# A change to a kernel

A Trainium2 kernel in Tile. Each change is traced through the code before it is run; then its result is given, and at the end why.

## The inputs

The reference program's inputs, by name, type and shape:

~~~text
x: float32 [1250, 1024]
src: int32 [40000]
dst: int32 [40000]
L0_gnn_W: float32 [1024, 1024]
L0_gnn_b: float32 [1024]
L0_ffn_Wq: float32 [16, 1024, 64]
L0_ffn_Wk: float32 [16, 1024, 64]
L0_ffn_Wv: float32 [16, 8, 1024, 64]
L0_ffn_Wo: float32 [16, 8, 64, 1024]
L0_ffn_Wsel_v: float32 [16, 8, 1024]
L0_ffn_Wsel_o: float32 [16, 8, 1024]
L0_ffn_ln1_g: float32 [1024]
L0_ffn_ln1_b: float32 [1024]
L0_ffn_ln2_g: float32 [1024]
L0_ffn_ln2_b: float32 [1024]
L0_ffn_W1: float32 [1024, 512]
L0_ffn_b1: float32 [512]
L0_ffn_W2: float32 [512, 1024]
L0_ffn_b2: float32 [1024]
~~~

## The kernel

This version passes the check below. Parts that the changes do not touch are left out, as marked.

~~~python
# ... lines 1 to 4 stand in the diff
from concourse import bass_isa, mybir
from concourse._compat import with_exitstack
from concourse.masks import make_identity
F32 = mybir.dt.float32
F32R = mybir.dt.float32r
F16 = mybir.dt.float16
BF16 = mybir.dt.bfloat16
I32 = mybir.dt.int32
AF = mybir.ActivationFunctionType
ALU = mybir.AluOpType
AX = mybir.AxisListType
PSUM = bass.MemoryType.PSUM
DRAM = bass.MemoryType.DRAM
N = 1250
E = 40000
D = 1024
H = 16
HD = 64
NX = 8
# ... lines 24 to 26 left out
P = 128
NT = 10
KT = 125
NZ = 4
CUT = NZ * KT
ND = D // P
# ... lines 33 to 48 stand in the diff
        lo, hi = (E * b / NT for b in (t, t + 1))
        more = [5.5 * (E * (b / NT) * (1 - b / NT)) ** 0.5 for b in (t, t + 1)]
        first = max(0, int((lo - more[0]) // P))
        last = min(NG - 1, int((hi + more[1]) // P))
        for g in range(first, last + 1):
            tiles[g].append(t)
    return tiles
@with_exitstack
def gnn_ffn_kernel(
# ... lines 58 to 75 left out
    b2: bass.AP,
    cos: bass.AP,
    sin: bass.AP,
    out: bass.AP,
):
    nc = tc.nc
    dram = ctx.enter_context(tc.tile_pool(name="dram", bufs=1, space=DRAM))
# ... lines 83 to 89 stand in the diff
    g_d = dram.tile([P, N], F32, name="g_d")
    big_d = [dram.tile([KT, N], F32, name=f"big_d{t}") for t in range(NT)]
    base = ctx.enter_context(tc.tile_pool(name="base", bufs=1))
    small = ctx.enter_context(tc.tile_pool(name="small", bufs=4))
    ident = base.tile([P, P], F32, name="ident")
    make_identity(nc, ident)
    eps = base.tile([P, 1], F32, name="eps")
    nc.vector.memset(eps, EPS)
    gate_v = base.tile([P, NT, P], F32, name="gate_v")
    raws = ctx.enter_context(tc.tile_pool(name="raws", bufs=2))
    ring = [(ctx.enter_context(tc.tile_pool(name="ring0", bufs=2)), 2)]
    turn = [0]
    def weights(block, lo_engine=None):
        k = turn[0]
        turn[0] = (k + 1) % sum(n for _, n in ring)
        for pool, n in ring:
            if k < n:
                break
            k -= n
        raw = raws.tile([P, D], F32, name="w_raw")
        nc.sync.dma_start(raw, block)
        hi = pool.tile([P, D], F32R, name="w_hi")
        nc.scalar.copy(hi, raw)
        lo = pool.tile([P, D], F32R, name="w_lo")
        (lo_engine or nc.gpsimd).tensor_tensor(lo, raw, hi.bitcast(F32), ALU.subtract)
        return hi, lo
    def grow(pool, n):
        ring.append((pool, n))
        turn[0] = 0
    def dot(p, lhs, rhs, start, stop):
# ... lines 120 to 136 stand in the diff
            for k in range(4):
                d0 = (4 * half + k) * P
                nc.tensor.transpose(p[:, k, :], y[:, d0 : d0 + P], ident[:KT, :KT])
            to = (slice(None), slice(4 * half, 4 * half + 4), slice(c0, c0 + KT))
            nc.scalar.copy(hi[to], p)
            nc.vector.tensor_tensor(lo[to], p, hi[to].bitcast(F32), ALU.subtract)
    def broadcast_row(pool, row, name):
        b = pool.tile([P, D], F32, name=name)
        nc.sync.dma_start(b, bass.AP(tensor=row.tensor, offset=row.offset, ap=[[0, P], [1, D]]))
        return b
    with ExitStack() as gctx:
        gpool = gctx.enter_context(tc.tile_pool(name="gpool", bufs=1))
        stream = gctx.enter_context(tc.tile_pool(name="stream", bufs=2))
# ... lines 150 to 175 stand in the diff
                        nc.sync.dma_start(ei[full : full + 1, :rest], node[full * ES :][None, :])
                    nc.sync.dma_start(ei[:full], node[: full * ES].rearrange("(s e) -> s e", e=ES))
                    nc.vector.tensor_copy(ef, ei)
# ... lines 179 to 190 stand in the diff
                    nc.vector.scalar_tensor_tensor(rcol, over, -float(FW), row if k == 1 else rcol,
# ... lines 192 to 203 stand in the diff
                b2r = bpool.tile([64, D], F32R, name="b2r")
                nc.scalar.copy(b2r, both)
                nc.vector.tensor_tensor(b2r[32:], both[32:], b2r[32:].bitcast(F32), ALU.subtract)
                ones2 = bpool.tile([64, P], F32, name="ones2")
# ... lines 208 to 237 stand in the diff
                    xt = xpool.tile([P, D], F32, name="xt")
# ... lines 239 to 278 stand in the diff
            for t in range(NT):
                for c in range(NT):
                    nc.tensor.matmul(pd[:, t : t + 1], lhsT=at16[:, c, KT * t : KT * (t + 1)], rhs=ones16[:KT],
                                     start=(c == 0), stop=(c == NT - 1))
            deg = bpool.tile([KT, NT], F32, name="deg")
            nc.vector.tensor_copy(deg, pd)
            nc.scalar.activation(ds[:KT], deg, AF.Sqrt)
# ... lines 286 to 294 left out
            nc.vector.tensor_scalar(bad, pt, float(E + N), None, op0=ALU.not_equal)
            nc.vector.tensor_copy(bad_i, bad)
        flag = nc.values_load(bad_i[0:1, 0:1], min_val=0, max_val=1)
        with tc.If(flag > 0):
            with tc.tile_pool(name="fpool", bufs=1) as fb, \
                    tc.tile_pool(name="fps", bufs=1, space=PSUM) as ps:
                ones_f = fb.tile([P, 1], F32, name="ones_f")
# ... lines 302 to 309 stand in the diff
                    nc.gpsimd.memset(cnt, 0.0)
                    nc.vector.tensor_copy(cnt[:, KT * t : KT * (t + 1)], ident[:KT, :KT])
                    with tc.For_i(0, SC) as s:
                        pa = ps.tile([KT, 3 * 512], F32, name="pa")
                        for g in range(G):
                            is_c = fb.tile([P, KT], F16, name="f_c", bufs=2)
                            nc.vector.tensor_scalar(is_c, iota[:, KT * t : KT * (t + 1)],
                                                    col3[:, bass.ds(s, 1), g], None, op0=ALU.is_equal)
                            is_r = fb.tile([P, N], F16, name="f_r", bufs=2)
# ... lines 319 to 337 left out
                nc.scalar.activation(ds[:KT], pd, AF.Sqrt)
                nc.vector.reciprocal(ds[:KT], ds[:KT])
                for t in range(NT):
                    p = ps.tile([KT, D], F32, name="fpx")
                    for c in range(NT):
# ... lines 343 to 350 stand in the diff
                                             start=(c == 0), stop=(c == NT - 1))
                    xt = fb.tile([KT, D], F32, name="fxt")
                    nc.sync.dma_start(xt, x[KT * t : KT * (t + 1), :])
                    nc.vector.scalar_tensor_tensor(xt, p, ds[:KT, t : t + 1], xt, op0=ALU.mult, op1=ALU.add)
# ... lines 355 to 439 stand in the diff
        nc.sync.dma_start(sin_s, sin)
        scale = tab.tile([P, 1], F32, name="scale")
        nc.vector.memset(scale[:HD], HD**-0.5)
# ... lines 443 to 471 stand in the diff
            nc.gpsimd.dma_start(kq, kq_d[h].bitcast(F32R))
            v2 = pool.tile([KT, NT, P], F32R, name="v2")
            nc.gpsimd.dma_start(v2, v_d[h].bitcast(F32R))
            for c in range(NQ):
                c0 = min(QB * c, N - QW)
                att = pool.tile([KT, NT, QW], F32, name="att", bufs=2)
# ... lines 478 to 485 left out
                part = pool.tile([KT, QW], F32, name="part")
# ... lines 487 to 491 left out
                hi = pool.tile([KT, NT, QW], F32R, name="att_hi")
                nc.scalar.copy(hi, att)
                part = pool.tile([KT, QW], F32, name="part")
# ... lines 495 to 497 left out
                lo = pool.tile([KT, NT, QW], F32R, name="att_lo")
# ... lines 499 to 501 left out
                p = psum.tile([P, QW], F32, name="po", bufs=1)
                for k in range(NT):
                    for part in (hi, lo):
                        nc.tensor.matmul(p, lhsT=v2[:, k, :], rhs=part[:, k, :],
                                         start=(k == 0 and part is hi), stop=(k == NT - 1 and part is lo))
                o = pool.tile([HD, QW], F32, name="o", bufs=2)
                nc.scalar.copy(o, p[HD:])
                nc.vector.tensor_tensor(o, p[:HD], o, ALU.add)
                nc.vector.reciprocal(total[:HD], total[:HD])
                nc.vector.tensor_tensor(o, o, total[:HD], ALU.mult)
                j, h2 = divmod(h, 2)
# ... lines 513 to 525 stand in the diff
            for t in range(NT):
                p = bank([KT, 512])
                for d in range(ND):
                    dot(p, z_of(t, d), [part[:, 512 * (d % 2) : 512 * (d % 2 + 1)] for part in w[d // 2]],
                        d == 0, d == ND - 1)
                gate = gate_v[:KT, t, NX * h : NX * (h + 1)]
                ve = pool.tile([KT, NX, HD], F32, name="ve")
                nc.vector.tensor_tensor(ve, p.rearrange("p (e k) -> p e k", e=NX),
                                        gate[:, :, None].to_broadcast([KT, NX, HD]), ALU.mult)
                v = pool.tile([KT, HD], F32, name="v")
                nc.vector.tensor_reduce(v, ve.rearrange("p e k -> p k e"), AX.X, ALU.add)
                v2 = pool.tile([KT, P], F32R, name="v2o")
                nc.scalar.copy(v2[:, :HD], v)
# ... lines 539 to 552 stand in the diff
                w = [weights(wo[j, 4 * half_e + i]) for i in range(4)]
                for c in range(NQ):
                    o = pool.tile([P, QB], F32, name="oc", bufs=2)
                    nc.sync.dma_start(o, o_d[j][:, QB * c : QB * (c + 1)])
                    gb = pool.tile([P, 4, QB], F32, name="gb", bufs=2)
                    for h2 in range(2):
                        r = NX * (2 * j + h2) + 4 * half_e
                        g = g_d[r : r + 4, QB * c : QB * (c + 1)]
                        nc.sync.dma_start(gb[HD * h2 : HD * (h2 + 1)],
                                          bass.AP(tensor=g.tensor, offset=g.offset, ap=[[0, HD], [N, 4], [1, QB]]))
                    for i in range(2):
                        mine = slice(KT * i, KT * (i + 1))
                        nc.vector.tensor_tensor(gb[:, :, mine], gb[:, :, mine],
                                                o[:, None, mine].to_broadcast([P, 4, KT]), ALU.mult)
                        hi = pool.tile([P, 4, KT], F32R, name="go_hi", bufs=2)
                        nc.scalar.copy(hi, gb[:, :, mine])
                        lo = pool.tile([P, 4, KT], F32R, name="go_lo", bufs=2)
                        nc.vector.tensor_tensor(lo, gb[:, :, mine], hi.bitcast(F32), ALU.subtract)
                        t = 2 * c + i
                        for half in range(2):
                            cols = slice(512 * half, 512 * half + 512)
                            p = bank([KT, 512])
                            for e in range(4):
                                dot(p, [part[:, e, :] for part in (hi, lo)], [part[:, cols] for part in w[e]],
# ... lines 577 to 640 stand in the diff
    ang = inv[:, None] * np.arange(N, dtype=np.float32)[None, :]
    cos = np.ones((2, HD, N), np.float32)
    sin = np.zeros((2, HD, N), np.float32)
    for a in range(2):
        cos[:, a * half : (a + 1) * half] = np.cos(ang)
        sin[:, a * half : (a + 1) * half] = np.sin(ang) * np.float32(2 * a - 1)
# ... lines 647 to 678 left out
def program(arrays):
    import concourse.bacc as bacc
    nc = bacc.Bacc("TRN2", target_bir_lowering=False, num_devices=1)
    args = [
        nc.dram_tensor(f"in_{name}", a.shape, mybir.dt.from_np(a.dtype), kind="ExternalInput").ap()
        for name, a in arrays.items()
    ]
    args.append(nc.dram_tensor("out_0", (N, D), F32, kind="ExternalOutput").ap())
# ... lines 687 to 694 left out
~~~

## The check

Each version is built for the chip and then run in the instruction-level simulator with its race detector on. The run must end, and the outputs must be finite and agree with the reference within bounds. A version can fail by a data race, a semaphore race, a deadlock, NaN or inf, wrong values, a read of memory that it has not written, or a refusal by the build. The simulator fills memory that was never written with NaN and refuses most reads of bytes that still belong to an earlier tile. Tile gives a tile its slot at its first write; tiles of one tag take their slots in the order in which the code first writes them, while other ready work may be reordered; a deadlock over slots is found when the kernel is built.

## Change 1, to the kernel above

~~~diff
--- before.py
+++ after.py
@@ -1,4 +1,5 @@
 from contextlib import ExitStack
+from itertools import islice
 import numpy as np
 import concourse.bass as bass
 import concourse.tile as tile
@@ -33,16 +34,16 @@
 NP = H // 2
 NF = F // P
 QW = 256
+IN_A = 45
 QB = 250
 NQ = N // QB
 ES = 1024
 SC = -(-E // ES)
 G = ES // P
 NG = -(-E // P)
-NFIELD = 5
-FW = N // NFIELD
-BITS = 5
-LIMIT = float(2 ** (24 - BITS * (NFIELD - 1)))
+NFIELD = 8
+FW = -(-N // NFIELD)
+BITS = 24 // NFIELD
 def cover():
     tiles = [[] for _ in range(NG)]
     for t in range(NT):
@@ -83,7 +84,6 @@
     xres_d = [dram.tile([KT, D], F32, name=f"xres_d{t}") for t in range(NT)]
     x1_d = [dram.tile([KT, D], F32, name=f"x1_d{t}") for t in range(NT)]
     z_d = [dram.tile([KT, D], F32, name=f"z_d{t}") for t in range(NT)]
-    h_d = [dram.tile([KT, D], F32, name=f"h_d{t}") for t in range(NT)]
     kq_d = [dram.tile([P, 3, N], F32, name=f"kq_d{h}") for h in range(H)]
     v_d = [dram.tile([KT, NT, P], F32, name=f"v_d{h}") for h in range(H)]
     o_d = [dram.tile([P, N], F32, name=f"o_d{j}") for j in range(NP)]
@@ -120,17 +120,24 @@
         nc.tensor.matmul(p, lhsT=lhs[0], rhs=rhs[0], start=start, stop=False)
         nc.tensor.matmul(p, lhsT=lhs[0], rhs=rhs[1], start=False, stop=False)
         nc.tensor.matmul(p, lhsT=lhs[1], rhs=rhs[0], start=False, stop=stop)
-    def normalize(out, x):
-        st = small.tile([P, 2, 6], F32, name="st")
+    def moments(x, tag):
+        st = small.tile([P, 2, 6], F32, name="st" + tag)
         for k in range(2):
             nc.vector.bn_stats(st[:KT, k, :], x[:, 512 * k : 512 * k + 512])
-        mv = small.tile([P, 2], F32, name="mv")
+        mv = small.tile([P, 2], F32, name="mv" + tag)
         nc.vector.bn_aggr(mv[:KT], st[:KT])
-        sd = small.tile([P, 1], F32, name="sd")
+        sd = small.tile([P, 1], F32, name="sd" + tag)
         nc.scalar.activation(sd[:KT], mv[:KT, 1:2], AF.Sqrt, bias=eps[:KT])
-        rs = small.tile([P, 1], F32, name="rs")
+        rs = small.tile([P, 1], F32, name="rs" + tag)
         nc.vector.reciprocal(rs[:KT], sd[:KT])
-        nc.vector.tensor_scalar(out, x, mv[:KT, 0:1], rs[:KT], op0=ALU.subtract, op1=ALU.mult)
+        return mv[:KT, 0:1], rs[:KT]
+    def normalize(out, x, tag):
+        mean, rs = moments(x, tag)
+        nc.vector.tensor_scalar(out, x, mean, rs, op0=ALU.subtract, op1=ALU.mult)
+    def affine(out, x, scale, shift, tag):
+        mean, rs = moments(x, tag)
+        nc.vector.scalar_tensor_tensor(out, x, mean, scale, op0=ALU.subtract, op1=ALU.mult)
+        nc.vector.scalar_tensor_tensor(out, out, rs, shift, op0=ALU.mult, op1=ALU.add)
     def transposed(hi, lo, c0, y, psum_tile):
         for half in range(2):
             p = psum_tile([P, 4, KT])
@@ -150,26 +157,27 @@
         at16 = gpool.tile([KT, NT, N], BF16, name="at16")
         ds = gpool.tile([P, NT], F32, name="ds")
         bad_i = gpool.tile([1, 1], I32, name="bad_i")
+        raw_ctx = gctx.enter_context(ExitStack())
+        rawp = raw_ctx.enter_context(tc.tile_pool(name="rawp", bufs=1, side="right"))
+        h_raw = [rawp.tile([KT, D], F32, name=f"h_raw{c}") for c in range(NT)]
         ends = {}
         e_ctx = gctx.enter_context(ExitStack())
         epool = e_ctx.enter_context(tc.tile_pool(name="epool", bufs=1))
         for name in ("c", "r"):
-            ends[name] = epool.tile([P, SC * G], F32, name="et" + name)
+            ends[name] = epool.tile([P, SC * G + NT], F32, name="et" + name)
         iota = epool.tile([P, N], F16, name="iota")
         nc.gpsimd.iota(iota, pattern=[[1, N]], base=0, channel_multiplier=0,
                        allow_small_or_imprecise_dtypes=True)
-        for t in range(NT):
-            nc.scalar.dma_start(xres_d[t], x[KT * t : KT * (t + 1), :])
         with ExitStack() as bctx:
             ps = bctx.enter_context(tc.tile_pool(name="bps", bufs=1, space=PSUM))
-            xpool = bctx.enter_context(tc.tile_pool(name="xpool", bufs=3))
+            xpool = bctx.enter_context(tc.tile_pool(name="xpool", bufs=2))
             bpool = bctx.enter_context(tc.tile_pool(name="bpool", bufs=1))
             with tc.tile_pool(name="ring1t", bufs=6) as r1:
                 grow(r1, 6)
                 full = E // ES
                 rest = E - full * ES
                 for name, node in (("c", dst), ("r", src)):
-                    ef = xpool.tile([P, ES], F32, name="xt")[:SC]
+                    ef = bpool.tile([P, ES], F32, name="ef")[:SC]
                     ei = ef.bitcast(I32)
                     if rest:
                         nc.gpsimd.memset(ei, -1)
@@ -179,12 +187,14 @@
                     p = ps.tile([P, G, SC], F32, name="pe", tag="tr", bufs=1)
                     for g in range(G):
                         nc.tensor.transpose(p[:, g, :], ef[:, g * P : (g + 1) * P], ident[:SC, :SC])
-                    nc.vector.tensor_copy(ends[name].rearrange("p (s g) -> p s g", g=G),
+                    nc.vector.tensor_copy(ends[name][:, : SC * G].rearrange("p (s g) -> p s g", g=G),
                                           p.rearrange("p g s -> p s g"))
+                    nc.gpsimd.iota(ends[name][:, SC * G :], pattern=[[KT, NT]], base=0, channel_multiplier=1,
+                                   allow_small_or_imprecise_dtypes=True)
                 col, row = ends["c"], ends["r"]
-                rcol = bpool.tile([P, SC * G], F32, name="rcol")
-                rval = bpool.tile([P, SC * G], F32, name="rval")
-                over = bpool.tile([P, SC * G], F32, name="over")
+                rcol = bpool.tile([P, SC * G + NT], F32, name="rcol")
+                rval = bpool.tile([P, SC * G + NT], F32, name="rval")
+                over = bpool.tile([P, SC * G + NT], F32, name="over")
                 nc.vector.memset(rval, 1.0)
                 for k in range(1, NFIELD):
                     nc.vector.tensor_scalar(over, row, float(FW * k), None, op0=ALU.is_ge)
@@ -192,12 +202,15 @@
                                                    op0=ALU.mult, op1=ALU.add)
                     step = float(2 ** (BITS * k) - 2 ** (BITS * (k - 1)))
                     nc.vector.scalar_tensor_tensor(rval, over, step, rval, op0=ALU.mult, op1=ALU.add)
-                own = bpool.tile([P, 2], F32, name="own")
-                nc.gpsimd.iota(own, pattern=[[KT, 2]], base=0, channel_multiplier=1,
-                               allow_small_or_imprecise_dtypes=True)
+                neg_rcol = over
+                nc.vector.tensor_scalar_mul(neg_rcol, rcol, -1.0)
+                neg_rval = bpool.tile([P, SC * G + NT], F32, name="neg_rval")
+                nc.vector.tensor_scalar_mul(neg_rval, rval, -1.0)
                 ident16 = bpool.tile([P, P], BF16, name="ident16")
                 nc.vector.tensor_copy(ident16, ident)
-                both = bpool.tile([64, D], F32, name="both")
+                ones16 = bpool.tile([P, 1], BF16, name="ones16")
+                nc.vector.memset(ones16, 1.0)
+                both = bpool.tile([P, ES], F32, name="both", tag="ef")[:64, :D]
                 nc.gpsimd.memset(both, 0.0)
                 for k in (0, 32):
                     nc.sync.dma_start(both[k : k + 1], gnn_b)
@@ -208,30 +221,46 @@
                 nc.vector.memset(ones2, 1.0)
                 ones2r = bpool.tile([64, P], F32R, name="ones2r")
                 nc.vector.tensor_copy(ones2r, ones2)
-                packed = bpool.tile([KT, NT, FW], F32, name="packed")
                 tiles = cover()
                 open_ = {}
+                peak = bpool.tile([KT, NT], F32, name="peak")
+                def one_hot(g, n, on_act):
+                    is_r = bpool.tile([P, FW], BF16, name="is_r", bufs=6)
+                    if on_act:
+                        away = bpool.tile([P, FW], F16, name="away", bufs=2)
+                        nc.scalar.activation(away[:n], iota[:n, :FW], AF.Abs, bias=neg_rcol[:n, g : g + 1])
+                        nc.scalar.activation(is_r[:n], away[:n], AF.Relu, bias=rval[:n, g : g + 1],
+                                             scale=neg_rval[:n, g : g + 1])
+                    else:
+                        nc.vector.tensor_scalar(is_r[:n], iota[:n, :FW], rcol[:n, g : g + 1], rval[:n, g : g + 1],
+                                                op0=ALU.is_equal, op1=ALU.mult)
+                    return is_r[:n]
                 def count(g):
                     into = tiles[g]
                     t0, n = into[0], len(into)
                     is_c = bpool.tile([P, 2 * KT], BF16, name="is_c", bufs=6)
                     nc.vector.tensor_scalar(is_c[:, : KT * n], iota[:, KT * t0 : KT * (t0 + n)],
                                             col[:, g : g + 1], None, op0=ALU.is_equal)
-                    is_r = bpool.tile([P, FW], BF16, name="is_r", bufs=6)
-                    nc.vector.tensor_scalar(is_r, iota[:, :FW], rcol[:, g : g + 1], rval[:, g : g + 1],
-                                            op0=ALU.is_equal, op1=ALU.mult)
+                    is_r = one_hot(g, P, g % 3 == 2)
                     for i, t in enumerate(into):
                         if t not in open_:
                             open_[t] = ps.tile([KT, FW], F32, name="pk", bufs=3)
                         nc.tensor.matmul(open_[t], lhsT=is_c[:, KT * i : KT * (i + 1)], rhs=is_r,
                                          start=(g == 0 or t not in tiles[g - 1]), stop=False)
                         if g == NG - 1 or t not in tiles[g + 1]:
-                            self_r = bpool.tile([P, FW], BF16, name="is_r", bufs=6)
-                            nc.vector.tensor_scalar(self_r[:KT], iota[:KT, :FW], own[:KT, t % 2 : t % 2 + 1],
-                                                    float(2 ** (BITS * (t // 2))), op0=ALU.is_equal, op1=ALU.mult)
-                            nc.tensor.matmul(open_[t], lhsT=ident16[:KT, :KT], rhs=self_r[:KT],
-                                             start=False, stop=True)
-                            nc.scalar.copy(packed[:, t, :], open_.pop(t))
+                            unpack(t)
+                def unpack(t):
+                    packed = open_.pop(t)
+                    nc.tensor.matmul(packed, lhsT=ident16[:KT, :KT], rhs=one_hot(SC * G + t, KT, False),
+                                     start=False, stop=True)
+                    packed_i = bpool.tile([KT, FW], I32, name="packed_i", bufs=2)
+                    nc.scalar.copy(packed_i, packed)
+                    nc.vector.tensor_reduce(peak[:, t : t + 1], packed_i, AX.X, ALU.max)
+                    fields = bpool.tile([KT, NFIELD, FW], I32, name="fields")
+                    for k in range(NFIELD):
+                        nc.vector.tensor_scalar(fields[:, k, :], packed_i, BITS * k, 2**BITS - 1,
+                                                op0=ALU.logical_shift_right, op1=ALU.bitwise_and)
+                    nc.scalar.copy(at16[:, t, :], fields.rearrange("p k c -> p (k c)")[:, :N])
                 ws = []
                 done = 0
                 for t in range(NT):
@@ -239,40 +268,30 @@
                     nc.sync.dma_start(xt[:KT], x[KT * t : KT * (t + 1), :])
                     if t == 0:
                         for d in range(ND):
-                            ws.append(weights(gnn_wt[d]))
+                            ws.append(weights(gnn_wt[d], nc.vector if d < 3 else nc.gpsimd))
                     y = stream.tile([P, D], F32, name="y")
-                    normalize(y[:KT], xt[:KT])
-                    yh = xpool.tile([P, ND, KT], F32R, name="yh", bufs=2)
-                    yl = xpool.tile([P, ND, KT], F32R, name="yl", bufs=2)
+                    normalize(y[:KT], xt[:KT], "l")
+                    yh = xpool.tile([P, ND, KT], F32R, name="yh")
+                    yl = xpool.tile([P, ND, KT], F32R, name="yl")
                     transposed(yh, yl, 0, y[:KT], lambda shape: ps.tile(shape, F32, name="tr2", bufs=2))
-                    hrow = stream.tile([KT, D], F32, name="hrow")
+                    pp = [ps.tile([KT, 512], F32, name="mm", bufs=2) for _ in range(2)]
                     for half in range(2):
-                        cols = slice(512 * half, 512 * half + 512)
-                        p = ps.tile([KT, 512], F32, name="mm", bufs=2)
-                        nc.tensor.matmul(p, lhsT=ones2r[:, :KT], rhs=b2r[:, cols], start=True, stop=False)
-                        for d in range(ND):
-                            dot(p, (yh[:, d, :], yl[:, d, :]), [w[:, cols] for w in ws[d]], False, d == ND - 1)
-                        nc.scalar.copy(hrow[:, cols], p)
-                    nc.sync.dma_start(h_d[t], hrow)
+                        nc.tensor.matmul(pp[half], lhsT=ones2r[:, :KT], rhs=b2r[:, 512 * half : 512 * half + 512],
+                                         start=True, stop=False)
+                    for d in range(ND):
+                        for half in range(2):
+                            dot(pp[half], (yh[:, d, :], yl[:, d, :]),
+                                [w[:, 512 * half : 512 * half + 512] for w in ws[d]], False, d == ND - 1)
+                    for half in range(2):
+                        nc.scalar.copy(h_raw[t][:, 512 * half : 512 * half + 512], pp[half])
                     upto = min(NG, -(-NG * (t + 1) // (NT - 1)))
                     for g in range(done, upto):
                         count(g)
                     done = upto
                 del ring[1:]
                 turn[0] = 0
-            packed_i = packed.bitcast(I32)
-            peak = bpool.tile([KT, 2], F32, name="peak")
-            for half in range(2):
-                some = slice(5 * half, 5 * half + 5)
-                nc.vector.tensor_reduce(peak[:, half : half + 1], packed[:, some, :], AX.XY, ALU.max)
-                nc.vector.tensor_copy(packed_i[:, some, :], packed[:, some, :])
-                for k in range(NFIELD):
-                    field = bpool.tile([KT, 5, FW], I32, name="field")
-                    nc.vector.tensor_scalar(field, packed_i[:, some, :], BITS * k, 2**BITS - 1,
-                                            op0=ALU.logical_shift_right, op1=ALU.bitwise_and)
-                    nc.scalar.copy(at16[:, some, FW * k : FW * (k + 1)], field)
-            ones16 = bpool.tile([P, 1], BF16, name="ones16")
-            nc.vector.memset(ones16, 1.0)
+            for t in range(NT):
+                nc.scalar.dma_start(xres_d[t], x[KT * t : KT * (t + 1), :])
             ones_c = bpool.tile([P, 1], F32, name="ones_c")
             nc.vector.memset(ones_c, 1.0)
             pd = ps.tile([KT, NT], F32, name="pd", tag="tr", bufs=1)
@@ -302,8 +321,8 @@
                 nc.vector.memset(ones_f, 1.0)
                 total = fb.tile([KT, N], F32, name="total")
                 nc.vector.memset(total, 0.0)
-                col3 = ends["c"].rearrange("p (s g) -> p s g", g=G)
-                row3 = ends["r"].rearrange("p (s g) -> p s g", g=G)
+                col3 = ends["c"][:, : SC * G].rearrange("p (s g) -> p s g", g=G)
+                row3 = ends["r"][:, : SC * G].rearrange("p (s g) -> p s g", g=G)
                 chunks = [(c, min(512, N - c)) for c in range(0, N, 512)]
                 for t in range(NT):
                     cnt = fb.tile([KT, N], F32, name="cnt")
@@ -343,8 +362,7 @@
                         bt = fb.tile([KT, KT], F32, name="bt", bufs=2)
                         nc.sync.dma_start(bt, big_d[c][:, KT * t : KT * (t + 1)])
                         hs = fb.tile([KT, D], F32, name="hs", bufs=2)
-                        nc.sync.dma_start(hs, h_d[c])
-                        nc.vector.tensor_scalar_mul(hs, hs, ds[:KT, c : c + 1])
+                        nc.vector.tensor_scalar_mul(hs, h_raw[c], ds[:KT, c : c + 1])
                         for half in range(2):
                             cols = slice(512 * half, 512 * half + 512)
                             nc.tensor.matmul(p[:, cols], lhsT=bt, rhs=hs[:, cols],
@@ -355,85 +373,102 @@
                     nc.sync.dma_start(xres_d[t], xt)
         e_ctx.close()
         psum = ctx.enter_context(tc.tile_pool(name="psum", bufs=1, space=PSUM))
-        def bank(shape, name="mm"):
-            return psum.tile(shape, F32, name=name, tag="mm", bufs=5)
+        def bank(shape):
+            return psum.tile(shape, F32, name="mm", tag="mm", bufs=5)
+        def side_bank(shape):
+            return psum.tile(shape, F32, name="s", tag="s", bufs=2)
         hpool = gctx.enter_context(tc.tile_pool(name="hpool", bufs=1))
         h_hi = [hpool.tile([KT, D], F32R, name=f"h_hi{c}") for c in range(NT)]
         h_lo = [hpool.tile([KT, D], F32R, name=f"h_lo{c}") for c in range(NT)]
-        for c in range(NT):
-            h = stream.tile([KT, D], F32, name="hrow")
-            nc.sync.dma_start(h, h_d[c])
-            nc.scalar.mul(h_hi[c], h, ds[:KT, c : c + 1])
-            nc.vector.scalar_tensor_tensor(h_lo[c], h, ds[:KT, c : c + 1], h_hi[c].bitcast(F32),
-                                           op0=ALU.mult, op1=ALU.subtract)
+        def sums(ts):
+            ats, pps = [], []
+            for t in ts:
+                at = hpool.tile([KT, NT, KT], F32R, name="at", bufs=2)
+                (nc.vector.tensor_copy if t == 0 else nc.scalar.copy)(at, at16[:, :, KT * t : KT * (t + 1)])
+                ats.append(at)
+                pps.append([bank([KT, 512]) for _ in range(2)])
+            for c in range(NT):
+                if ts[0] == 0:
+                    nc.scalar.mul(h_hi[c], h_raw[c], ds[:KT, c : c + 1])
+                    nc.vector.scalar_tensor_tensor(h_lo[c], h_raw[c], ds[:KT, c : c + 1], h_hi[c].bitcast(F32),
+                                                   op0=ALU.mult, op1=ALU.subtract)
+                for at, pp in zip(ats, pps):
+                    for part in (h_hi, h_lo):
+                        for half in range(2):
+                            nc.tensor.matmul(pp[half], lhsT=at[:, c, :],
+                                             rhs=part[c][:, 512 * half : 512 * half + 512],
+                                             start=(c == 0 and part is h_hi), stop=(c == NT - 1 and part is h_lo))
+            zs = []
+            for t, pp in zip(ts, pps):
+                x1 = stream.tile([P, D], F32, name="y")
+                nc.sync.dma_start(x1[:KT], xres_d[t])
+                for half in range(2):
+                    cols = slice(512 * half, 512 * half + 512)
+                    nc.vector.scalar_tensor_tensor(x1[:KT, cols], pp[half], ds[:KT, t : t + 1], x1[:KT, cols],
+                                                   op0=ALU.mult, op1=ALU.add)
+                z = hpool.tile([P, D], F32, name="z", bufs=2)
+                normalize(z[:KT], x1[:KT], "g")
+                nc.sync.dma_start(z_d[t], z[:KT])
+                nc.sync.dma_start(x1_d[t], x1[:KT])
+                zs.append(z)
+            return zs
+        zs = sums([0, 1])
+        raw_ctx.close()
         z_ctx = ctx.enter_context(ExitStack())
         zpool = z_ctx.enter_context(tc.tile_pool(name="zpool", bufs=1, side="right"))
         zT = [[zpool.tile([P, ND, CUT], F32R, name=f"zT0{k}") for k in range(2)]]
-        for t in range(NT):
-            at = hpool.tile([KT, NT, KT], F32R, name="at", bufs=2)
-            nc.scalar.copy(at, at16[:, :, KT * t : KT * (t + 1)])
-            x1 = stream.tile([P, D], F32, name="y")
-            nc.sync.dma_start(x1[:KT], xres_d[t])
-            pp = [bank([KT, 512]) for _ in range(2)]
-            for c in range(NT):
-                for part in (h_hi, h_lo):
-                    for half in range(2):
-                        nc.tensor.matmul(pp[half], lhsT=at[:, c, :], rhs=part[c][:, 512 * half : 512 * half + 512],
-                                         start=(c == 0 and part is h_hi), stop=(c == NT - 1 and part is h_lo))
-            for half in range(2):
-                cols = slice(512 * half, 512 * half + 512)
-                nc.vector.scalar_tensor_tensor(x1[:KT, cols], pp[half], ds[:KT, t : t + 1], x1[:KT, cols],
-                                               op0=ALU.mult, op1=ALU.add)
-            z = hpool.tile([P, D], F32, name="z", bufs=2)
-            normalize(z[:KT], x1[:KT])
-            nc.sync.dma_start(x1_d[t], x1[:KT])
-            nc.sync.dma_start(z_d[t], z[:KT])
-            if t < NZ:
-                transposed(zT[0][0], zT[0][1], KT * t, z[:KT], bank)
+        for t in range(2, NT):
+            new = sums([t])
+            if t - 2 < NZ:
+                transposed(zT[0][0], zT[0][1], KT * (t - 2), zs.pop(0)[:KT], side_bank)
+                zs += new
     grow(ctx.enter_context(tc.tile_pool(name="ring1", bufs=3)), 3)
     zpool2 = z_ctx.enter_context(tc.tile_pool(name="zpool2", bufs=1, side="right"))
     zT.append([zpool2.tile([P, ND, N - CUT], F32R, name=f"zT1{k}") for k in range(2)])
     def z_of(t, d):
         k = t if t < NZ else t - NZ
         return [part[:, d, KT * k : KT * (k + 1)] for part in zT[t >= NZ]]
-    with tc.tile_pool(name="gatep", bufs=1) as wpool, tc.tile_pool(name="gatet", bufs=2) as tmp:
+    def rest_of_z(pool):
+        for t in range(NZ, NT):
+            z = pool.tile([KT, D], F32, name="zb")
+            nc.sync.dma_start(z, z_d[t])
+            transposed(zT[1][0], zT[1][1], KT * (t - NZ), z, side_bank)
+            yield
+    def gates(wpool, tmp):
         first_wins = wpool.tile([P, NX], F32, name="first_wins")
         nc.gpsimd.iota(first_wins, pattern=[[-1, NX]], base=NX, channel_multiplier=0,
                        allow_small_or_imprecise_dtypes=True)
         gT = wpool.tile([P, N], F32, name="gT")
         sel = [weights(wsel[k]) for k in range(2)]
+        wide = [KT, 2 * H, NX]
+        order = first_wins[:KT, None, :].to_broadcast(wide)
+        def pick(chosen, v, m):
+            nc.vector.tensor_reduce(m, v, AX.X, ALU.max)
+            nc.vector.tensor_tensor(chosen, v, m[:, :, None].to_broadcast(wide), ALU.is_equal)
+            nc.vector.tensor_tensor(chosen, chosen, order, ALU.mult)
+            nc.vector.tensor_reduce(m, chosen, AX.X, ALU.max)
+            nc.vector.tensor_tensor(chosen, chosen, m[:, :, None].to_broadcast(wide), ALU.is_equal)
         for t in range(NT):
-            if t >= NZ:
-                z = tmp.tile([KT, D], F32, name="zb")
-                nc.sync.dma_start(z, z_d[t])
-                transposed(zT[1][0], zT[1][1], KT * (t - NZ), z, bank)
-            p = bank([KT, 2 * P])
+            p = side_bank([KT, 2 * P])
             for d in range(ND):
                 w = [part[:, 2 * P * (d % 4) : 2 * P * (d % 4 + 1)] for part in sel[d // 4]]
                 dot(p, z_of(t, d), w, d == 0, d == ND - 1)
             s, a, b, c = (tmp.tile([KT, 2 * H, NX], F32, name=k) for k in ("s", "a", "b", "chosen"))
             m = tmp.tile([KT, 2 * H], F32, name="m")
-            wide = [KT, 2 * H, NX]
-            order = first_wins[:KT, None, :].to_broadcast(wide)
             nc.scalar.activation(s.rearrange("p h e -> p (h e)"), p, AF.Sigmoid)
-            def pick(chosen, v):
-                nc.vector.tensor_reduce(m, v, AX.X, ALU.max)
-                nc.vector.tensor_tensor(chosen, v, m[:, :, None].to_broadcast(wide), ALU.is_equal)
-                nc.vector.tensor_tensor(chosen, chosen, order, ALU.mult)
-                nc.vector.tensor_reduce(m, chosen, AX.X, ALU.max)
-                nc.vector.tensor_tensor(chosen, chosen, m[:, :, None].to_broadcast(wide), ALU.is_equal)
-            pick(c, s)
+            pick(c, s, m)
             nc.vector.scalar_tensor_tensor(a, c, -2.0, s, op0=ALU.mult, op1=ALU.add)
-            pick(b, a)
+            pick(b, a, m)
             nc.vector.tensor_tensor(c, c, b, ALU.add)
             nc.vector.tensor_tensor(gate_v[:KT, t, :].rearrange("p (h e) -> p h e", h=H), s[:, :H, :], c[:, :H, :],
                                     ALU.mult)
             nc.vector.tensor_tensor(a[:, H:, :], s[:, H:, :], c[:, H:, :], ALU.mult)
-            pg = bank([P, KT])
+            pg = psum.tile([P, KT], F32, name="po", bufs=1)
             nc.tensor.transpose(pg, a[:, H:, :].rearrange("p h e -> p (h e)"), ident[:KT, :KT])
             nc.scalar.copy(gT[:, KT * t : KT * (t + 1)], pg)
+            yield
         nc.sync.dma_start(g_d, gT)
-    with tc.tile_pool(name="qktab", bufs=1) as tab, tc.tile_pool(name="qkwork", bufs=2) as work:
+    def queries_keys(tab, work):
         cos_s = tab.tile([P, N], F32, name="cos_s")
         nc.sync.dma_start(cos_s, cos)
         sin_s = tab.tile([P, N], F32, name="sin_s")
@@ -443,29 +478,47 @@
         nc.vector.memset(scale[HD:], 1.0)
         turn16 = [(i + NROT // 2) % NROT for i in range(NROT)]
         chunks = [(0, 0, CUT), (1, 0, 376), (1, 376, N - CUT - 376)]
-        for h in range(H):
-            w = weights(wqk[h])
-            hi = work.tile([P, N], F32R, name="qk_hi")
-            lo = work.tile([P, N], F32R, name="qk_lo")
-            for part2, c0, n in chunks:
-                p = bank([P, n])
-                for d in range(ND):
-                    dot(p, [part[:, P * d : P * (d + 1)] for part in w],
-                        [part[:, d, c0 : c0 + n] for part in zT[part2]], d == 0, d == ND - 1)
-                at_ = slice(CUT * part2 + c0, CUT * part2 + c0 + n)
-                raw = work.tile([P, CUT], F32, name="raw")[:, :n]
-                nc.scalar.mul(raw, p, scale)
-                turned = work.tile([P, CUT], F32, name="turned")[:, :n]
-                nc.vector.stream_shuffle(turned, raw, turn16)
-                nc.vector.tensor_tensor(turned, turned, sin_s[:, at_], ALU.mult)
-                nc.vector.tensor_tensor(raw, raw, cos_s[:, at_], ALU.mult)
-                nc.vector.tensor_tensor(raw, raw, turned, ALU.add)
-                nc.scalar.copy(hi[:, at_], raw)
-                nc.gpsimd.tensor_tensor(lo[:, at_], raw, hi[:, at_].bitcast(F32), ALU.subtract)
-            for k, part in enumerate((hi.bitcast(F32), lo.bitcast(F32))):
-                nc.sync.dma_start(kq_d[h][HD * k : HD * (k + 1), 0, :], part[HD:])
-                for half in range(2):
-                    nc.sync.dma_start(kq_d[h][HD * half : HD * (half + 1), 1 + k, :], part[:HD])
+        pieces = [(h, k) for h in range(H) for k in range(3)]
+        pieces[:6] = [(0, 0), (1, 0), (0, 1), (0, 2), (1, 1), (1, 2)]
+        heads = {}
+        for h, k in pieces:
+            if h not in heads:
+                heads[h] = (weights(wqk[h]), work.tile([P, N], F32R, name="qk_hi"),
+                            work.tile([P, N], F32R, name="qk_lo"))
+            w, hi, lo = heads[h]
+            part2, c0, n = chunks[k]
+            p = bank([P, n])
+            for d in range(ND):
+                dot(p, [part[:, P * d : P * (d + 1)] for part in w],
+                    [part[:, d, c0 : c0 + n] for part in zT[part2]], d == 0, d == ND - 1)
+            at_ = slice(CUT * part2 + c0, CUT * part2 + c0 + n)
+            raw = work.tile([P, CUT], F32, name="raw")[:, :n]
+            nc.scalar.mul(raw, p, scale)
+            turned = work.tile([P, CUT], F32, name="turned")[:, :n]
+            nc.vector.stream_shuffle(turned, raw, turn16)
+            nc.vector.tensor_tensor(turned, turned, sin_s[:, at_], ALU.mult)
+            nc.vector.tensor_tensor(raw, raw, cos_s[:, at_], ALU.mult)
+            nc.vector.tensor_tensor(raw, raw, turned, ALU.add)
+            nc.scalar.copy(hi[:, at_], raw)
+            nc.gpsimd.tensor_tensor(lo[:, at_], raw, hi[:, at_].bitcast(F32), ALU.subtract)
+            if k == 2:
+                for j, part in enumerate((hi.bitcast(F32), lo.bitcast(F32))):
+                    nc.sync.dma_start(kq_d[h][HD * j : HD * (j + 1), 0, :], part[HD:])
+                    for half in range(2):
+                        nc.sync.dma_start(kq_d[h][HD * half : HD * (half + 1), 1 + j, :], part[:HD])
+            yield
+    def interleave(main, side, first, every):
+        due = float(first)
+        for k, _ in enumerate(main):
+            while k + 1 >= due:
+                due = due + every if next(side, "end") != "end" else float("inf")
+        for _ in side:
+            pass
+    with tc.tile_pool(name="qktab", bufs=1) as tab, tc.tile_pool(name="qkwork", bufs=2) as work, \
+            tc.tile_pool(name="gatet", bufs=2) as tmp:
+        turns = queries_keys(tab, work)
+        interleave(islice(turns, 2), rest_of_z(work), 1, 1 / 3)
+        interleave(turns, gates(tab, tmp), 1, 3)
     def attention(heads, pool):
         for h in heads:
             kq = pool.tile([P, 3, N], F32R, name="kq")
@@ -513,13 +566,6 @@
                 nc.sync.dma_start(o_d[j][HD * h2 : HD * (h2 + 1), QB * c : QB * (c + 1)],
                                   o[:, QB * c - c0 : QB * (c + 1) - c0])
                 yield
-    def interleave(main, side, first, every):
-        due = float(first)
-        for k, _ in enumerate(main):
-            while k + 1 >= due:
-                due = due + every if next(side, "end") != "end" else float("inf")
-        for _ in side:
-            pass
     def values(pool):
         for h in range(H):
             w = [weights(wv[h, k]) for k in range(4)]
@@ -539,14 +585,10 @@
                 nc.gpsimd.tensor_tensor(v2[:, HD:], v, v2[:, :HD].bitcast(F32), ALU.subtract)
                 nc.sync.dma_start(v_d[h][:, t, :], v2.bitcast(F32))
                 yield
-    with tc.tile_pool(name="vpool", bufs=2) as vpool, tc.tile_pool(name="attp", bufs=1) as apool:
-        interleave(values(vpool), attention(range(H // 2), apool), 21, 3.45)
-    z_ctx.close()
-    grow(ctx.enter_context(tc.tile_pool(name="ring2", bufs=2)), 2)
-    acc_pool = ctx.enter_context(tc.tile_pool(name="acc_pool", bufs=1))
-    acc = [acc_pool.tile([KT, D], F32, name=f"acc{t}") for t in range(NT)]
-    def outputs(pool):
+    acc = []
+    def outputs(acc_pool, pool):
         for t in range(NT):
+            acc.append(acc_pool.tile([KT, D], F32, name=f"acc{t}"))
             nc.sync.dma_start(acc[t], z_d[t])
         for j in range(NP):
             for half_e in range(2):
@@ -577,64 +619,75 @@
                                     e == 0, e == 3)
                             nc.vector.tensor_tensor(acc[t][:, cols], acc[t][:, cols], p, ALU.add)
                         yield
-    with tc.tile_pool(name="gop", bufs=1) as gop:
-        with tc.tile_pool(name="attp2", bufs=1) as apool:
-            main = outputs(gop)
-            few = (next(main) for _ in range(140))
-            interleave(few, attention(range(H // 2, H), apool), 1, 3.4)
-        ftab_ring = ctx.enter_context(tc.tile_pool(name="ring3", bufs=1, side="right"))
-        ftab = ctx.enter_context(tc.tile_pool(name="ftab", bufs=1, side="right"))
-        work = ctx.enter_context(tc.tile_pool(name="fwork", bufs=2, side="right"))
-        grow(ftab_ring, 1)
-        for _ in main:
-            pass
-    b1_s = ftab.tile([P, NF], F32, name="b1_s")
-    nc.sync.dma_start(b1_s, b1)
-    g1, c1 = broadcast_row(ftab, ln1_g, "g1"), broadcast_row(ftab, ln1_b, "c1")
-    b2_s = broadcast_row(ftab, b2, "b2_s")
-    g2, c2 = broadcast_row(ftab, ln2_g, "g2"), broadcast_row(ftab, ln2_b, "c2")
-    w1s = [weights(w1[k]) for k in range(4)]
-    w2s = [weights(w2[k]) for k in range(4)]
-    for c in range(NQ):
-        sT = [work.tile([P, ND, QW], F32R, name=f"sT{k}") for k in range(2)]
-        x1s = []
-        for i in range(2):
-            s = acc[2 * c + i]
-            normalize(s, s)
-            nc.vector.tensor_tensor(s, s, g1[:KT], ALU.mult)
-            nc.vector.tensor_tensor(s, s, c1[:KT], ALU.add)
-            transposed(sT[0], sT[1], KT * i, s, bank)
-            nc.gpsimd.tensor_tensor(s, s, b2_s[:KT], ALU.add)
+    def feed_forward(ftab, work):
+        b1_s = ftab.tile([P, NF], F32, name="b1_s")
+        nc.sync.dma_start(b1_s, b1)
+        g1, c1 = broadcast_row(ftab, ln1_g, "g1"), broadcast_row(ftab, ln1_b, "c1")
+        b2_s = broadcast_row(ftab, b2, "b2_s")
+        g2, c2 = broadcast_row(ftab, ln2_g, "g2"), broadcast_row(ftab, ln2_b, "c2")
+        def first_norm(c):
+            sT = [work.tile([P, ND, QW], F32R, name=f"sT{k}") for k in range(2)]
+            for i in range(2):
+                s = acc[2 * c + i]
+                affine(s, s, g1[:KT], c1[:KT], "a")
+                transposed(sT[0], sT[1], KT * i, s, side_bank)
+                nc.gpsimd.tensor_tensor(s, s, b2_s[:KT], ALU.add)
+            for part in sT:
+                nc.scalar.copy(part[:, :, 2 * KT :], part[:, :, : QW - 2 * KT].bitcast(F32))
+            return sT
+        def last_norm(t):
+            s = acc[t]
             x1 = work.tile([KT, D], F32, name="x1")
-            nc.sync.dma_start(x1, x1_d[2 * c + i])
+            nc.sync.dma_start(x1, x1_d[t])
             nc.gpsimd.tensor_tensor(x1, x1, c2[:KT], ALU.add)
-            x1s.append(x1)
-        for part in sT:
-            nc.scalar.copy(part[:, :, 2 * KT :], part[:, :, : QW - 2 * KT].bitcast(F32))
-        hT = [work.tile([P, NF, QW], F32R, name=f"hT{k}", bufs=1) for k in range(2)]
-        for f in range(NF):
-            p = bank([P, QW])
-            for d in range(ND):
-                w = [part[:, 512 * (d % 2) + P * f : 512 * (d % 2) + P * (f + 1)] for part in w1s[d // 2]]
-                dot(p, w, [part[:, d, :] for part in sT], d == 0, d == ND - 1)
-            r = work.tile([P, QW], F32, name="relu")
-            nc.scalar.activation(r, p, AF.Relu, bias=b1_s[:, f : f + 1])
-            nc.scalar.copy(hT[0][:, f, :], r)
-            nc.vector.tensor_tensor(hT[1][:, f, :], r, hT[0][:, f, :].bitcast(F32), ALU.subtract)
-        for i in range(2):
-            s = acc[2 * c + i]
-            for half in range(2):
-                cols = slice(512 * half, 512 * half + 512)
-                p = bank([KT, 512])
-                for f in range(NF):
-                    dot(p, [part[:, f, KT * i : KT * (i + 1)] for part in hT], [part[:, cols] for part in w2s[f]],
-                        f == 0, f == NF - 1)
-                nc.vector.tensor_tensor(s[:, cols], s[:, cols], p, ALU.add)
-            normalize(s, s)
-            nc.vector.tensor_tensor(s, s, g2[:KT], ALU.mult)
-            nc.vector.tensor_tensor(s, s, x1s[i], ALU.add)
-            t = 2 * c + i
+            affine(s, s, g2[:KT], x1, "b")
             nc.sync.dma_start(out[KT * t : KT * (t + 1), :], s)
+        sT = first_norm(0)
+        yield
+        w1s = [weights(w1[k]) for k in range(4)]
+        w2s = [weights(w2[k], nc.vector if k % 2 else nc.gpsimd) for k in range(4)]
+        for c in range(NQ):
+            hT = [work.tile([P, NF, QW], F32R, name=f"hT{k}", bufs=1) for k in range(2)]
+            for f in range(NF):
+                p = bank([P, QW])
+                for d in range(ND):
+                    w = [part[:, 512 * (d % 2) + P * f : 512 * (d % 2) + P * (f + 1)] for part in w1s[d // 2]]
+                    dot(p, w, [part[:, d, :] for part in sT], d == 0, d == ND - 1)
+                r = work.tile([P, QW], F32, name="relu")
+                nc.scalar.activation(r, p, AF.Relu, bias=b1_s[:, f : f + 1])
+                nc.scalar.copy(hT[0][:, f, :], r)
+                nc.vector.tensor_tensor(hT[1][:, f, :], r, hT[0][:, f, :].bitcast(F32), ALU.subtract)
+            if c + 1 < NQ:
+                sT = first_norm(c + 1)
+            for i in range(2):
+                s = acc[2 * c + i]
+                for half in range(2):
+                    cols = slice(512 * half, 512 * half + 512)
+                    p = bank([KT, 512])
+                    for f in range(NF):
+                        dot(p, [part[:, f, KT * i : KT * (i + 1)] for part in hT],
+                            [part[:, cols] for part in w2s[f]], f == 0, f == NF - 1)
+                    nc.vector.tensor_tensor(s[:, cols], s[:, cols], p, ALU.add)
+                last_norm(2 * c + i)
+    f_ctx = ctx.enter_context(ExitStack())
+    with tc.tile_pool(name="attp", bufs=1) as apool:
+        heads = attention(range(H), apool)
+        with tc.tile_pool(name="vpool", bufs=2) as vpool:
+            interleave(values(vpool), islice(heads, IN_A), 12, 148 / IN_A)
+        z_ctx.close()
+        grow(ctx.enter_context(tc.tile_pool(name="ring2", bufs=3, side="right")), 3)
+        acc_pool = ctx.enter_context(tc.tile_pool(name="acc_pool", bufs=1, side="right"))
+        gop = ctx.enter_context(tc.tile_pool(name="gop", bufs=1, side="right"))
+        main = outputs(acc_pool, gop)
+        interleave(islice(main, 140), heads, 1, 139 / (H * NQ - IN_A))
+    ftab = f_ctx.enter_context(tc.tile_pool(name="ftab", bufs=1))
+    work = f_ctx.enter_context(tc.tile_pool(name="fwork", bufs=2))
+    tail = feed_forward(ftab, work)
+    for t, _ in enumerate(main):
+        if t == 14:
+            next(tail)
+    for _ in tail:
+        pass
 def rotation():
     half = NROT // 2
     inv = np.float32(10000.0) ** (-np.arange(half, dtype=np.float32) / np.float32(half))
~~~

### Trace

**1. The diff in order.**
- Import of `islice`; `IN_A = 45`; NFIELD 5 to 8, FW 250 to 157, BITS 5 to 3; `LIMIT` and `h_d` removed.
- `moments`, `normalize(..., tag)`, `affine`: `small` tags become four sets.
- `rawp` (right side, ten `h_raw` tiles); `ends`, `rcol`, `rval`, `over` widen to 330 columns; `both` shares tag `ef`.
- `one_hot` (ScalarE or VectorE), `unpack` per tile, `peak` [125, 10]; two `mm` banks per t; the `xres_d` fill moves later.
- The fallback reads `h_raw`. `side_bank` (tag `s`, 2) is new; `sums` runs tiles 0 and 1 together and delays the transposes.
- Gates and queries/keys become interleaved generators; one `attp`; ring2 of 3; `feed_forward` is a generator.

**2. Packing.** SC = 40, G = 8, so SC*G = 320; NG = 313. Row 0 gives field 0, column 0. Row 625 gives k = 3, column 154. Row 1249 gives k = 7, column 150. `fields` has 8*157 = 1256 columns, and `[:, :N]` keeps 1250 in the order k*157 + c, which is the row number. Eight 3-bit fields fill 24 bits, so any in-range sum is exact in fp32, and the weights (at most 2^21) are exact in bf16. A count of 8 or more changes the total, which `float(E + N)` with `not_equal` catches.

**3. Self edges.** Does column `SC * G + t` hold 125t + p? The iota uses `pattern=[[KT, NT]]`, `channel_multiplier=1`, so t = 9, p = 124 gives 1249. The same field loop converts it, since `rcol` and `rval` span 330 columns. `[:, : SC * G]` comes from the transposes and the rest from the iota, so every column is written before `over` reads it.

**4. ScalarE one-hot.** `away` = |iota - rcol|, at most 157 and exact in fp16. Then Relu(rval - rval*away) is rval at 0 and 0 for 1 and above. Padding -1 gives away of at least 1, hence 0. `neg_rcol = over` overwrites `over` only after the loop's last read, and Tile tracks that reuse. Bias and scale are [P,1] fp32 pointers, the form the Trainium skill's ScalarE page gives for ACTIVATE.

**5. `unpack`.** The group in `open_[t]` closes with the identity matmul (`start=False, stop=True`); K = 125 on both operands. ScalarE reads PSUM into I32 SBUF; VectorE shifts SBUF integers. All ten `at16` and `peak` columns are written, t = 0 to 9. Lines 286 to 294 are left out, so how they use `peak`, and whether they name `LIMIT`, cannot be seen. No printed line names `LIMIT` after its removal.

**6. PSUM.** Build: `tr` 1, `pk` 3, `tr2` 2, `mm` 2, eight banks. The two `pp` groups lie in separate banks, so neither start flag clears the other's bits; the Trainium skill's PSUM page limits that clearing to one bank. Later: `mm` 5, `s` 2, `po` 1, again eight. `side_bank([P, 4, KT])` is 2000 bytes, one bank. The left-out attention lines are not visible.

**7. Build-phase space, in bytes.** base 5664, small 4*640 = 2560, raws 8192, ring0 16384, gpool 25120, stream 8192, rawp 40960, epool 5216, xpool 24192, ring1t 49152: 185632. bpool: ef 4096, four columns 5376, ident16 256, ones16 32, b2r 4096, ones2 and ones2r 1024, peak 64, is_r 1920, away 640, is_c 3072, packed_i 1280, fields 5024, ones_c and deg 96: 26976. The total is 212608 against about 208 KiB, or about 212,800. That leaves about 200, from which a few hidden small tiles at 32 bytes must come. It holds on the printed lines.

**8. Sums-phase space.** 66112 + 40960 + hpool (81920 + 10048 + 8192 = 100160) = 207232. Room is left. After `raw_ctx.close()`, zpool's 32000 fits in the space released.

**9. Slots of `z`, bufs=2.** z0 and z1 fill both. At t = 2, `sums([2])` writes z2 before the code transposes z0: does it block? z2's normalize needs z0's release, which needs z0's transposes and its store. Those need `s` banks, which `sums` does not use, and z0, which `sums([0, 1])` writes. None needs z2, and ready work may pass the waiting write. At t = 5, z5 waits for z3, transposed in the same manner, or for z4, whose only reader is its store; at t = 9 z7's only other reader is its store. No cycle forms. Indices: t - 2 = 0..3 with `zs.pop(0)` gives z0..z3.

**10. `zT` before its readers.** The first two pieces, (0,0) and (1,0), read only `zT[0]`. `rest_of_z` has six steps; `for _ in side: pass` drains what is left of them before (0,1) reads `zT[1]`.

**11. Weight ring under gates.** Ring size is 5: heads 0 and 1 take ring0, `sel` two of ring1, head 2 the third. Head 5 may wait in ring1 for head 2's slot. Gates use `s`, `po`, `tmp`, `gT` and no further weight, so they advance without head 5. Their last next sends `gT` to `g_d`, at count 31 of 46.

**12. Attention order.** Head h starts at value step 12 + 16.4h or later, while `v_d[h]` is complete at 10h + 10. For h = 8 this is 143 against 90. Outputs j = 4 begins at step 80, when head 9 is long finished; j = 7 begins after 140, and attention's last step is due near 136. `islice(main, 140)` consumes exactly 140.

**13. Tail.** Of the last 20 steps, t == 14 leaves acc[0..4] final, and `first_norm(0)` takes acc[0], acc[1]. `sT` for c + 1 uses the second buffer; the w2 loop reads `hT` only. 64 output weights return `turn` to 0, and w1s plus w2s fill the eight slots. `affine` computes (x - mean)*g, then *rs + shift, which equals the old chain.

**14. Tail space, in bytes.** base through ring1: 57376; ring2 24576; acc 40960; gop 2048 + 8000 + 8064 = 18112; ftab 20512; fwork 32768 + 8192 + 8192 + 2048 = 51200. The total is 212736, which leaves about 100 below about 212,800.

**15. Value/attention space.** 57376 + zT 80000 + vpool 5632 + printed attp tiles 65184 = 208192. Left-out tiles add to that, so the total cannot be formed; the change adds only 1920 from `small` here.

**16. Fallback and `xres_d`.** The ten fills precede the `If`, whose writes to the same tiles Tile orders after them. `h_raw` is whole by then, both halves copied for every t.

**17. Weighing.** No fault follows from the printed lines. The riskiest new access is z2's write while z0 still awaits its transpose; `transposed(zT[0][0], zT[0][1], KT * (t - 2), zs.pop(0)[:KT], side_bank)` closes it, as it depends on nothing of z2. What remains is the narrow space of steps 7 and 14 and the unseen users of `LIMIT`; either would be a refusal by the build. The forecast is a pass.

Verdict before the run: it passes the check (chance of passing: 75 in 100).

### Result

The version passed the check.

## Why change 1 passed

A near version read memory that it had not written, or went out of bounds:

~~~text
RuntimeError: Attempt to read data for sbuf tensor zT10_5539 (id: 1400) accessed memory that's potentially conflicting with
  - w_hi_315 (line 111, id: 58)
  - h_lo6_4834 (line 382, id: 1324)
~~~

From that version to this one:

~~~diff
--- before.py
+++ after.py
@@ -1,4 +1,4 @@
 from contextlib import ExitStack
-from itertools import chain
+from itertools import islice
 import numpy as np
 import concourse.bass as bass
@@ -517,5 +517,7 @@
     with tc.tile_pool(name="qktab", bufs=1) as tab, tc.tile_pool(name="qkwork", bufs=2) as work, \
             tc.tile_pool(name="gatet", bufs=2) as tmp:
-        interleave(queries_keys(tab, work), chain(rest_of_z(work), gates(tab, tmp)), 1, 1)
+        turns = queries_keys(tab, work)
+        interleave(islice(turns, 2), rest_of_z(work), 1, 1 / 3)
+        interleave(turns, gates(tab, tmp), 1, 3)
     def attention(heads, pool):
         for h in heads:
@@ -672,5 +674,5 @@
         heads = attention(range(H), apool)
         with tc.tile_pool(name="vpool", bufs=2) as vpool:
-            interleave(values(vpool), (next(heads) for _ in range(IN_A)), 12, 148 / IN_A)
+            interleave(values(vpool), islice(heads, IN_A), 12, 148 / IN_A)
         z_ctx.close()
         grow(ctx.enter_context(tc.tile_pool(name="ring2", bufs=3, side="right")), 3)
@@ -678,10 +680,10 @@
         gop = ctx.enter_context(tc.tile_pool(name="gop", bufs=1, side="right"))
         main = outputs(acc_pool, gop)
-        interleave((next(main) for _ in range(140)), heads, 1, 139 / (H * NQ - IN_A))
+        interleave(islice(main, 140), heads, 1, 139 / (H * NQ - IN_A))
     ftab = f_ctx.enter_context(tc.tile_pool(name="ftab", bufs=1))
     work = f_ctx.enter_context(tc.tile_pool(name="fwork", bufs=2))
     tail = feed_forward(ftab, work)
     for t, _ in enumerate(main):
-        if t == 4:
+        if t == 14:
             next(tail)
     for _ in tail:
~~~

The place most easily broken is the read of `zT[1]` by queries and keys. `pieces[:6]` puts (0, 1) third, and its chunk `(1, 0, 376)` reads columns 0 to 375: tiles 4, 5, 6 and one column of tile 7. `rest_of_z` writes one such tile per step, so four steps must come first.

In this version `interleave(islice(turns, 2), rest_of_z(work), 1, 1 / 3)` runs only (0, 0) and (1, 0), which read `zT[0]`. Its `for _ in side: pass` then finishes what is left of the six steps before `turns` goes on.

The near version had `chain(rest_of_z(work), gates(tab, tmp)), 1, 1`, one side step per piece. Only tiles 4 and 5, columns 0 to 249, were written in code before (0, 1) read up to 375. The message fits: `zT10` is `zT[1]` with k = 0, and the bytes read still belonged to `w_hi` and `h_lo6`. The message does not name the reading instruction; the (0, 1) matmul is likely. The deciding rule, that a tile is read only where the code has already written it, comes from the code order and the simulator's refusal, not from a skill page.

On a chip. No chip run of this version is shown, and a pass in the simulator leaves that open.

The trace in hindsight. The forecast was right. Step 10 decided it: all six steps are done before (0, 1) reads `zT[1]`, the last two of them by "for _ in side: pass". Recounted, step 15 has one false number: the printed attp tiles come to 64160, not 65184, because the two `part` tiles have one name and so share a slot and the tile of `total` is not printed. The sum there is then 207168, not 208192; its conclusion, that the whole cannot be formed, stands. Step 17 named the write of z2 as the riskiest access; the near run shows that the read of `zT[1]` was a closer risk, already closed in step 10. The pass settles the doubts left open: the about 200 bytes of step 7, the about 100 of step 14, the sum that step 15 could not form, and the users of `LIMIT` in step 5. Those steps, and the overflow check in step 2, rested partly on left-out lines. The trace named no fault.

To carry over. When a producer generator is interleaved with its consumer, count for the first consumer step that needs its data how many producer steps precede it in code, and compare the columns written with the columns that the chunk reads.
